# A change to a kernel

A Trainium2 kernel in raw Bass. Each change is traced through the code before it is run; then its result is given, and at the end why.

## The inputs

The reference program's inputs, by name, type and shape:

~~~text
x: float32 [16, 512, 128]
adj: float32 [512, 512]
L0_gnn_alpha_train: float32 [512]
L0_gnn_w: float32 [128, 128]
L0_gnn_d: float32 [128]
L0_gnn_fc_in_w: float32 [128, 128]
L0_gnn_fc_in_b: float32 [128]
L1_gnn_W1: float32 [128, 128]
L1_gnn_b1: float32 [128]
L1_gnn_W2: float32 [128, 128]
L1_gnn_b2: float32 [128]
~~~

## The kernel

This version passes the check below. Parts that the changes do not touch are left out, as marked.

~~~python
import math
import numpy as np
import concourse.bass as bass
from concourse import mybir
from contextlib import ExitStack
F32 = mybir.dt.float32
ALU = mybir.AluOpType
ACT = mybir.ActivationFunctionType
AX = mybir.AxisListType
P = 128
N = 512
T = N // P
D = 128
B = 16
C = B * D
STEPS = 8
BINOMIAL = [[math.comb(n, i) for i in range(STEPS + 1)] for n in range(STEPS + 1)]
DT = 1.0 / STEPS
LEAF = 16
LEVELS = [32, 64, 128, 256, 512]
EPS = 2.0 ** -24
LN_EPS = 1e-5
TINY = 1e-34
BIG = 1024.0
CHUNKS = 24
SWEEPS = 4
SMALLEST_SQUARE = 1e-36
STEEPEST = 1e18
CHAIN = 8
PANEL = 16
SPARK = 1e-16
STEP3 = 3
EULER_GROUPS = 127
EULER_UNITS = 551
STREAMS = {4: (2, 3, 5), 3: (2, 2, 4), 2: (0, 0, 1), 1: (0, 0, 0)}
BY_TENSOR = 5
NEWTON = 9
INV = 7
def shape_constants():
    p = np.arange(P)
    k = (np.arange(T)[None, :] * P + p[:, None])[:, :, None]
    c = np.arange(N)[None, None, :]
    q = np.arange(P)
    sib = np.zeros((P, INV, P))
    for s in range(INV):
        w = 1 << s
        sib[:, s] = (p[:, None] // (2 * w) == q[None] // (2 * w)) & (p[:, None] // w != q[None] // w)
    return {
        "c_ident": np.concatenate([np.eye(P), np.eye(P)[:, :1]], 1),
        "c_before": (c < k).reshape(P, T * N),
        "c_notafter": (BIG * (c <= k)).reshape(P, T * N),
        "c_iota": np.broadcast_to(np.arange(N)[None], (P, N)),
        "c_leaf": (c[:, 0] // LEAF == p[:, None]),
        "c_base": np.stack([(k[:, :, 0] // b) * b for b in LEVELS], 1).reshape(P, len(LEVELS) * T),
        "c_own": np.stack([(p[:, None] // b == q[None] // b) for b in LEVELS[:2]], 1).reshape(P, 2 * P),
        "c_sib": sib.reshape(P, INV * P),
        "c_upper": (q[None] > p[:, None]),
        "c_lower": (q[None] < p[:, None]),
        "c_eye": np.broadcast_to(np.stack([np.eye(LEAF), np.eye(LEAF)[::-1]]).reshape(1, 2 * LEAF * LEAF), (P, 2 * LEAF * LEAF)),
    }
class Chain:
    def __init__(self, eng, sem):
        self.eng, self.sem, self.n = eng, sem, 0
    def __call__(self, ins):
        self.post(ins)
        self.sync()
    def post(self, ins):
        ins.then_inc(self.sem, 1)
        self.n += 1
    def sync(self):
        self.eng.wait_ge(self.sem, self.n)
    def mark(self, ins):
        self.post(ins)
        return self.n
    def wait(self, number):
        self.eng.wait_ge(self.sem, number)
    def restart(self):
        self.sync()
        self.eng.sem_clear(self.sem)
        self.n = 0
def take(eng, sem):
    eng.wait_ge(sem, 1)
    eng.sem_clear(sem)
def wide(ap, n):
    return ap.unsqueeze(2).broadcast_to([ap.shape[0], ap.shape[1], n])
def eig_gnn(nc, x, adj, alpha, w, d, fcw, fcb, W1, b1, W2, b2, consts, out, stop=99):
    ctx = ExitStack()
    with ctx:
        def sb(name, shape):
            return ctx.enter_context(nc.sbuf_tensor(name, shape, F32))
        def sem(name):
            return ctx.enter_context(nc.semaphore(name))
        ps = [ctx.enter_context(nc.psum_tensor(f"ps{i}", [P, N], F32)) for i in range(8)]
        ident = sb("ident", [P, P + 1])
        iota = sb("iota", [P, N])
        G = sb("G", [P, STEPS, P])
# ... lines 97 to 102 left out
        before = sb("before", [P, T, N])
# ... lines 104 to 123 left out
        A = sb("A", [P, T, N])
        AsT = sb("AsT", [P, T, N])
        UR = sb("UR", [P, 2 * T * N])
        U = UR[:, 0:T * N].rearrange("p (t n) -> p t n", t=T)
# ... lines 128 to 130 left out
        m1 = sb("m1", [P, T, N])
# ... lines 132 to 137 left out
        NL = N // LEAF
# ... lines 139 to 145 left out
        roots = qspace[:, 512:512 + 9 * LEAF].rearrange("p (k a b) -> p k a b", k=3, a=3)
# ... lines 147 to 233 left out
        merge_chain = sem("merge_chain")
# ... lines 235 to 278 left out
        couplings_z_ready = sem("couplings_z_ready")
        z_rows_ready = sem("z_rows_ready")
        permutation_ready = sem("permutation_ready")
        sorted_rows_ready = sem("sorted_rows_ready")
        sorted_vectors_ready = sem("sorted_vectors_ready")
        z_squares_ready = sem("z_squares_ready")
        z_roots_ready = sem("z_roots_ready")
        basis_ready = sem("basis_ready")
        basis_transposed = sem("basis_transposed")
        basis_t_stored = sem("basis_t_stored")
        square_lengths_ready = sem("square_lengths_ready")
        lengths_ready = sem("lengths_ready")
        coefficients_ready = sem("coefficients_ready")
        coefficients_transposed = sem("coefficients_transposed")
        coefficients_t_stored = sem("coefficients_t_stored")
        new_vectors_ready = sem("new_vectors_ready")
        new_vectors_stored = sem("new_vectors_stored")
        BF16 = mybir.dt.bfloat16
        lanes = sb("lanes", [P, 42, T])
        split = ctx.enter_context(nc.sbuf_tensor("split", [P, 4, 2 * T], BF16))
        blocks = sb("blocks", [P, 6, N // LEVELS[0]])
        rows = [hT[:, i * 540:i * 540 + N + 2] for i in range(15)]
        perm16 = h[:, 1, 0:T * N // 2].bitcast(BF16).rearrange("p (t n) -> p t n", t=T)
        inv = h[:, 0, :].rearrange("p (t n) -> p t n", t=T)
        prod = h[:, 2, 0:N]
        m2w = h[:, 3, :].rearrange("p (t n) -> p t n", t=T)
        U_row = h[:, 2, N:2 * N]
        own_m = h[:, 2, 2 * N:2 * N + 3 * P].rearrange("p (a b) -> p a b", a=3)
        NPART = 3
        m1w = m1[:, :, :].rearrange("p t n -> p (t n)")
        lnv = sb("lnv", [P, 4, B])
# ... lines 310 to 315 left out
        def windows(b):
            wl = max(b, P)
            return [(w, wl, range(w // P, (w + wl) // P)) for w in range(0, N, wl)]
        def window(b, j):
            wl = max(b, P)
            w0 = j * P // wl * wl
            return slice(w0, w0 + wl)
        def while_leaves_left(eng, more, ready, sweep, after=None):
            left = eng.alloc_register("leaves_left")
            eng.wait_ge(ready, 1)
            eng.sem_clear(ready)
            with eng.Fori(0, CHUNKS):
                eng.reg_load(left, more[0:1, 0:1].bitcast(mybir.dt.int32))
                with eng.If_ne(left, 0):
                    with eng.Fori(0, SWEEPS):
                        sweep()
                    if after:
                        after()
                    take(eng, ready)
        NOTE = small[:, 23:24]
        S0, RN, Q, RQ, HK, RB, SG, GT, GZ, INVB, NINVB, U1, TMP, P0, BETAQ, RB0, HAL = (small[:, i:i + 1] for i in range(17))
        NA, CY = small[:, 44:49], small[:, 50:52]
        XN, N2, AL = (NA[:, i:i + 1] for i in (2, 3, 4))
        corr, y, z, ucN, tcol, y0, acorr, yq = (c4[:, i, :] for i in range(8))
        MB, SPART, MBS = small[:, 32:33], small[:, 33:34], small[:, 34:36]
# ... lines 341 to 343 left out
        def tiles_on(k):
            return slice((k + 1) // P, T)
        def window_of(k):
            tp = (k + 1) // P
            return tp, T - tp, (k + 1) % P
        def panels():
            for kb in range(PANEL, N - 1, PANEL):
                tp, n_on, pp = window_of(kb)
                if kb + 3 + n_on < N - 1:
                    yield kb, tp, n_on
# ... lines 354 to 358 left out
        def panel_stage(k):
            kb = k - k % PANEL
            if kb in panel_at and k - kb < 3 + panel_at[kb][2]:
                return (kb, k - kb) + panel_at[kb]
            return None
        def column_of(k, tiles, s):
            return pairs[:, tiles, k, s]
# ... lines 366 to 384 left out
        def euler_units(k):
            return units_of[k]
        def product_by_tensor(k):
            return window_of(k)[1] == 1 or BY_TENSOR <= window_of(k)[1]
# ... lines 389 to 401 left out
        def place_leaf(eng, b):
            p0 = (b % per) * LEAF
            eng.dma_start(Vt[p0:p0 + LEAF, b // per, b * LEAF:(b + 1) * LEAF], Zq[b:b + 1, :, :]).then_inc(leaves_placed, 16)
        @block.sync
        def _(sp):
            sp.dma_start(m1[:, :, :], adj.rearrange("(j p) n -> p j n", p=P)).then_inc(adj_loaded, 16)
            sp.dma_start(ident[:, :], consts["c_ident"]).then_inc(tables_loaded, 16)
            sp.dma_start(lower[:, :], consts["c_lower"]).then_inc(tables_loaded, 16)
# ... lines 410 to 450 left out
        def _(pe):
# ... lines 452 to 464 left out
            def spread(bank, column, t=0):
                for j in range(t, T):
                    last = nc.tensor.transpose(bank[:, j * P:(j + 1) * P], column[:, j:j + 1].broadcast_to([P, P]),
                                               ident[:, 0:P])
                return last
            pe.wait_ge(inverse_roots_ready, 1)
            spread(ps[0], c4[:, 10, :]).then_inc(inverse_roots_row_ready, 1)
            def euler():
# ... lines 473 to 493 left out
                nc.tensor.matmul(ps[6 + n % 2][:, tile(0)], wTd[:, :], wT[:, :], start=True, stop=False)
                nc.tensor.matmul(ps[6 + n % 2][:, tile(0)], ident[:, 0:P], cI[:, :], start=False, stop=True).then_inc(euler_ready, 1)
                n += 1
                yield
# ... lines 498 to 597 left out
            def reflected_product(k):
                tp, n_on, pp = window_of(k)
                if n_on >= 2:
                    pe.wait_ge(z_ready, k + 1)
                    nc.tensor.matmul(ps[4][:, 64:65], ones[:, :], SPART, start=True, stop=True).then_inc(s_ready, 1)
                else:
                    pe.wait_ge(zq_ready, k + 1)
                    nc.tensor.matmul(ps[4][:, 64:66], z[:, 0:1].broadcast_to([P, P]), flat[:, tp, 2 * k:2 * k + 4:3],
                                     start=True, stop=True).then_inc(s_ready, 1)
            def keep_clock(halves):
                for _ in range(halves):
                    nc.tensor.matmul(ps[1][:, 0:2 * P].rearrange("p (a d) -> p a d", a=2), ident[:, 0:P],
                                     ident[:, 0:P].unsqueeze(1).broadcast_to([P, 2, P]), start=True, stop=True)
# ... lines 611 to 620 left out
                def pivot_row():
                    if npend:
                        pe.wait_ge(r_ready, k)
                        nc.tensor.matmul(ps[4][:, 0:2 * npend], over(one), flat[:, tp, 2 * first:2 * k],
                                         start=True, stop=True).then_inc(pivot_row_ready, 1)
# ... lines 626 to 716 left out
            def count_left():
                take(pe, left_ready)
                nc.tensor.matmul(ps[0][0:1, 0:1], qs[:, 8:9], ones[0:NL, 0:1], start=True, stop=True).then_inc(left_summed, 1)
# ... lines 720 to 863 left out
        def _(pool):
# ... lines 865 to 881 left out
            def preparations():
                pool.wait_ge(weights_loaded, 16 * 8)
                ts(dcol[:, :], dcol[:, :], 0.0, 1.0, ALU.max, ALU.min).then_inc(constants_ready, 1)
                pool.wait_ge(gate_ready, 1)
                yield
# ... lines 887 to 934 left out
            def products():
                z.post(tt(zcos[:, :, :], Zr[:, :, :], over_rows(cos_r), ALU.mult))
                z(nc.gpsimd.tensor_copy(znsin[:, :, :], over_rows(nsin_r)))
                tt(zsin[:, :, :], Zr[:, :, :], over_rows(nsin_r), ALU.mult).then_inc(products_ready, 1)
            def finish_rotations():
                take(pool, carry_ready)
                z(tt(Zr[:, :, 1:LEAF], carry[:, :, 1:LEAF], over_rows(cos_r)[:, :, 0:LEAF - 1], ALU.mult))
                z.post(tt(Zr[:, :, 1:LEAF], Zr[:, :, 1:LEAF], zsin[:, :, 0:LEAF - 1], ALU.subtract))
                z(nc.gpsimd.tensor_copy(Zr[:, :, 0:1], carry[:, :, 0:1]))
                z.restart()
            def sweep():
                finish_rotations()
                nc.gpsimd.tensor_copy(rots[0:1, 2, LEAF - 1:LEAF], rots[0:1, 0, LEAF - 1:LEAF]).then_inc(rotations_applied, 1)
                take(pool, rotations_ready)
                products()
# ... lines 950 to 955 left out
        def _(act):
            def layernorm_scalar(done):
                for j in range(T):
                    act.wait_ge(centred_ready, done + j + 1)
                    nc.scalar.activation(m1w[:, :], hT[:, j * C:(j + 1) * C] if done else h[:, j, :],
                                         ACT.Square).then_inc(squares_ready, 1)
                    act.wait_ge(variances_ready, done + j + 1)
                    nc.scalar.activation(lnv[:, 1, :], lnv[:, 0, :], ACT.Sqrt).then_inc(deviations_ready, 1)
            act.wait_ge(alpha_loaded, 16)
            nc.scalar.activation(c4[:, 13, :], al4[:, :], ACT.Exp, scale=-1.0).then_inc(gate_exp_ready, 1)
            act.wait_ge(degrees_ready, 1)
            nc.scalar.activation(c4[:, 9, :], c4[:, 8, :], ACT.Sqrt).then_inc(degree_roots_ready, 1)
            def euler():
                n = 0
# ... lines 970 to 1049 left out
            for k in range(N - 1):
# ... lines 1051 to 1060 left out
                act.wait_ge(dots_ready, k + 1)
                nc.scalar.activation(S0, ps[2][:, 2 * npend + 1:2 * npend + 2], ACT.Sqrt).then_inc(root_ready, 1)
                if npend:
                    nc.scalar.activation(NA, ps[2][:, 2 * npend - 2:2 * npend + 3], ACT.Copy).then_inc(root_ready, 1)
# ... lines 1065 to 1117 left out
            def sweep():
                take(act, shift_square_ready)
                nc.scalar.activation(qs[:, 1:2], qs[:, 0:1], ACT.Sqrt).then_inc(shift_root_ready, 1)
                take(act, pair_square_ready)
                nc.scalar.activation(qs[:, 3:4], qs[:, 2:3], ACT.Sqrt).then_inc(pair_root_ready, 1)
                take(act, sweep_squares_ready)
                nc.scalar.activation(roots[:, 1, :, :], roots[:, 0, :, :], ACT.Sqrt).then_inc(sweep_roots_ready, 1)
            while_leaves_left(act, more_a, more_a_ready, sweep)
            act.wait_ge(vt_zeroed, 1)
            act.wait_ge(leaf_vectors_ready, 1)
            for b in range(1, NL, 2):
                place_leaf(act, b)
            if stop <= 3:
                return
            for li, b in enumerate(LEVELS):
                act.wait_ge(z_squares_ready, li + 1)
                nc.scalar.activation(rows[9][:, 1:N + 1], rows[4][:, 1:N + 1], ACT.Sqrt).then_inc(z_roots_ready, 1)
                act.wait_ge(basis_transposed, li + 1)
                for i in range(T):
                    win = window(b, i)
                    last = nc.scalar.activation(m3[:, i, win], ps[i][:, win], ACT.Copy)
                last.then_inc(basis_t_stored, 1)
                act.wait_ge(square_lengths_ready, li + 1)
                nc.scalar.activation(lanes[:, 30, :], lanes[:, 29, :], ACT.Sqrt).then_inc(lengths_ready, 1)
                act.wait_ge(coefficients_transposed, li + 1)
                for i in range(T):
                    win = window(b, i)
                    last = nc.scalar.activation(A[:, i, win], ps[4 + i][:, win], ACT.Copy)
                last.then_inc(coefficients_t_stored, 1)
                act.wait_ge(new_vectors_ready, li + 1)
                for j in range(T):
                    win = window(b, j)
                    last = nc.scalar.activation(Vt[:, j, win], ps[j][:, win], ACT.Copy)
                last.then_inc(new_vectors_stored, 1)
            if stop <= 4:
# ... lines 1153 to 1173 left out
        def _(dve):
# ... lines 1175 to 1189 left out
            c(ts(pos, deg, 0.0, None, ALU.is_gt))
            ts(dmx, deg, TINY, None, ALU.max).then_inc(degrees_ready, 1)
            dve.wait_ge(degree_roots_ready, 1)
            c(nc.vector.reciprocal(dis, dsq))
# ... lines 1194 to 1224 left out
            def sums(out, tiles, n_on, first, npend, bank, space):
                swapped = bank[:, 0:2 * npend].rearrange("p (l s) -> p l s", s=2)[:, :, ::-1]
                if n_on == 1:
                    return h_.mark(stt(out=space[:, 0:2 * npend].rearrange("p (l s) -> p l s", s=2),
                                       in0=pairs[:, T - 1, first:first + npend, :], scalar=1.0, in1=swapped,
                                       op0=ALU.mult, op1=ALU.mult, accum_out=out[:, 0:1])), None
                mine = space[:, 0:n_on * 2 * npend]
                return h_.mark(tt(mine.rearrange("p (t l s) -> p t l s", t=n_on, s=2), pairs[:, tiles, first:first + npend, :],
                                  swapped.unsqueeze(1).broadcast_to([P, n_on, npend, 2]), ALU.mult)), mine
            def reduced(out, products, n_on):
                number, mine = products
                if n_on == 1:
                    return number
                h_.wait(number)
                return h_.mark(nc.vector.tensor_reduce(out[:, 0:n_on], mine.rearrange("p (t l) -> p t l", t=n_on), AX.X, ALU.add))
            def next_reflected(k):
# ... lines 1241 to 1245 left out
                if npend:
                    dve.wait_ge(pivot_row_ready, k)
                    h_.wait(reduced(acorr, sums(acorr, on, n_on, first, npend, ps[4], am[:, 192:384]), n_on))
                    h_(tt(a1, mat[:, on, k + 1], acorr[:, here], ALU.add))
                else:
# ... lines 1251 to 1257 left out
                if n_on > 1:
                    dve.wait_ge(zq_ready, k + 1)
                    dve.wait_ge(u_ready, k + 1)
                    stt(out=am[:, 508:508 + n_on], in0=column_of(k, on, 1), scalar=1.0, in1=column_of(k, on, 0),
                        op0=ALU.mult, op1=ALU.mult, accum_out=SPART).then_inc(z_ready, 1)
            narrow_from = next(k for k in range(N) if window_of(k)[1] == 1)
            state = {"panel": 0, "added": 0}
            def householder(k):
# ... lines 1266 to 1298 left out
                inverse = h_.mark(nc.vector.reciprocal(RB0, S0))
                h_.wait(inverse)
                dve.wait_ge(root_ready, 2 * k + 2)
                has_rn = h_.mark(stt(out=RN, in0=N2, scalar=RB0, in1=S0, op0=ALU.mult, op1=ALU.add))
                if k:
                    tb, nb, _ = window_of(k - 1)
                    dve.wait_ge(s_ready, k)
                    has_hk = h_.mark(ts(HK, ps[4][:, 64:65], RQ, -0.5, ALU.mult, ALU.mult))
                    h_.wait(has_hk)
                    has_fix = h_.mark(stt(out=ps[2][:, 2 * npend - 1:2 * npend], in0=NA[:, 0:1], scalar=HK,
                                          in1=NA[:, 1:2] if nb > 1 else ps[4][:, 65:66], op0=ALU.mult, op1=ALU.add))
# ... lines 1310 to 1312 left out
                if npend and not final:
                    dve.wait_ge(r_ready, k)
                    h_.wait(has_fix)
                    products = sums(corr, on, n_on, first, npend, ps[2], am[:, 0:192])
                h_.wait(has_rn)
                has_rb = h_.mark(nc.vector.reciprocal(RB, RN))
                if npend and not final:
# ... lines 1320 to 1322 left out
                if wide_now:
                    h_.wait(has_rb)
                    dve.wait_ge(signs_ready, 3 * k + 2)
                    stt(out=INVB, in0=P0, scalar=8.0, in1=RB, op0=ALU.mult, op1=ALU.mult).then_inc(invb_ready, 1)
                if not final:
# ... lines 1328 to 1330 left out
                    if npend:
                        h_.wait(has_corr)
                        if not wide_now:
                            dve.wait_ge(y0_ready, by_tensor[k])
# ... lines 1335 to 1338 left out
                if wide_now:
# ... lines 1340 to 1342 left out
                    stt(out=am[:, 504:504 + n_on], in0=y[:, here], scalar=1.0, in1=x_now,
                        op0=ALU.mult, op1=ALU.mult, accum_out=CY[:, 0:1]).then_inc(y_ready, 1)
                    h_.wait(has_q)
                    nc.vector.reciprocal(RQ, Q).then_inc(rq_ready, 1)
                    has_ninvb = h_.mark(stt(out=NINVB, in0=P0, scalar=-8.0, in1=RB, op0=ALU.mult, op1=ALU.mult))
                    ts(beta, RN, P0, 2.0, ALU.mult, ALU.mult).then_inc(beta_ready, 1)
# ... lines 1349 to 1351 left out
                else:
                    dve.wait_ge(signs_ready, 3 * k + 2)
                    h_.wait(has_rb)
                    has_ninvb = h_.mark(stt(out=NINVB, in0=P0, scalar=-8.0, in1=RB, op0=ALU.mult, op1=ALU.mult))
                    ts(beta, RN, P0, 2.0, ALU.mult, ALU.mult).then_inc(beta_ready, 1)
                    if final:
                        return
                    h_.wait(has_q)
                    nc.vector.reciprocal(RQ, Q).then_inc(rq_ready, 1)
                    masks = lower[:, pp:pp + 2][:, ::-1]
                    h_.wait(has_ninvb)
                    has_mb = h_.mark(tt(MBS, masks, NINVB.broadcast_to([P, 2]), ALU.mult))
                    dve.wait_ge(rq_ready, k + 1)
                    dve.wait_ge(x_ready, k + 1)
                    stt(out=ucN[:, 0:2], in0=x_now[:, 0:1].broadcast_to([P, 2]), scalar=RQ, in1=masks,
                        op0=ALU.mult, op1=ALU.mult).then_inc(ucn_ready, 1)
                    h_.wait(has_mb)
                    dve.wait_ge(y_done, k + 1)
                    has_tcol = h_.mark(stt(out=tcol[:, 0:2], in0=MBS, scalar=y[:, 0:1], in1=sparks[:, (k + 2) % P, :],
                                           op0=ALU.mult, op1=ALU.subtract))
                dve.wait_ge(cy_ready, k + 1)
                h_.wait(has_ninvb)
                has_tmp = h_.mark(stt(out=TMP, in0=NINVB, scalar=ps[3][:, 8:9], in1=ps[3][:, 9:10], op0=ALU.mult, op1=ALU.add))
                h_.wait(has_tmp)
                dve.wait_ge(ucn_ready, k + 1)
                if not wide_now:
# ... lines 1378 to 1432 left out
            def magnitude(out, x):
                return nc.vector.scalar_tensor_tensor(out=out, in0=x, scalar=-1.0, in1=x, op0=ALU.mult, op1=ALU.max)
            U32 = mybir.dt.uint32
            R = NL
# ... lines 1437 to 1456 left out
            LEFT, REV, FWD, RF = S1(8), S1(9), S1(10), S1(11)
# ... lines 1458 to 1460 left out
            D_, E_ = Dq[:, 0:LEAF], Eq[:, 0:LEAF]
# ... lines 1462 to 1472 left out
            W_ = lambda i: qw[:, i, :]
# ... lines 1474 to 1476 left out
            V_ = lambda i: qv[:, i, 1:LEAF + 1]
            NEXT = lambda i: qv[:, i, 2:LEAF + 2]
            PREV = lambda i: qv[:, i, 0:LEAF]
# ... lines 1480 to 1483 left out
            XR, ROOTS, HALVES = roots[:, 0, :, :], roots[:, 1, :, :], roots[:, 2, :, :]
# ... lines 1485 to 1501 left out
            def picked(acc, arr, onehot, scratch):
                q.post(stt(out=scratch, in0=arr, scalar=1.0, in1=onehot, op0=ALU.mult, op1=ALU.mult, accum_out=acc))
            DL, _, EL, DL1, DIF, E4, _, SG1, SG2, DEN, TWO, NTWO, MR = (S1(i) for i in range(12, 25))
            NSIG = S1(25)
# ... lines 1506 to 1583 left out
            def pivots():
                for n, i in enumerate(range(LEAF - 2, -1, -1)):
                    inverse = q.mark(nc.vector.reciprocal(at(TV, i + 1), at(QV if n else AV, i + 1)))
                    two_by_two(2 * n)
                    q.wait(inverse)
                    pivot = q.mark(stt(out=at(QV, i), in0=at(TV, i + 1), scalar=at(NB, i), in1=at(AV, i),
                                       op0=ALU.mult, op1=ALU.add))
                    two_by_two(2 * n + 1)
                    q.wait(pivot)
            def sweep():
# ... lines 1594 to 1663 left out
                q(tt(XR[:, 2, :], XR[:, 2, :], PREV(BQ), ALU.add))
                ts(XR, XR, TINY, None, ALU.max).then_inc(sweep_squares_ready, 1)
                q(nc.vector.copy_predicated(V_(GN), wm(ohl), NSIG.broadcast_to([R, LEAF])))
                q.post(tt(V_(DN), V_(GAM), V_(GN), ALU.subtract))
# ... lines 1668 to 1688 left out
            def count_left():
                nc.vector.tensor_copy(S1(62), S1(61)).then_inc(left_ready, 1)
                take(dve, left_summed)
                nc.vector.tensor_copy(more_a[:, :], ps[0][0:1, 0:1]).then_inc(more_a_ready, 1)
                nc.vector.tensor_copy(more_g[:, :], ps[0][0:1, 0:1]).then_inc(more_g_ready, 1)
                nc.vector.tensor_copy(more_p[:, :], ps[0][0:1, 0:1]).then_inc(more_p_ready, 1)
                nc.vector.tensor_copy(more_d[:, :], ps[0][0:1, 0:1]).then_inc(more_d_ready, 1)
# ... lines 1696 to 1702 left out
            L = lambda i: lanes[:, i, :]
# ... lines 1704 to 1707 left out
            def own_value(dst, src):
                for j in range(T):
                    g.post(stt(out=junk[:, j * P:(j + 1) * P], in0=src[:, j * P:(j + 1) * P], scalar=1.0,
                               in1=ident[:, 0:P], op0=ALU.mult, op1=ALU.mult, accum_out=dst[:, j:j + 1]))
                g.sync()
            sg, ae2, u = qrow, am[:, 0:N], U_row
            ORG = small[:, 20:21]
            OWN, LOWOWN, OWNPEN = own_m[:, 0, :], own_m[:, 1, :], own_m[:, 2, :]
# ... lines 1716 to 1728 left out
            CHANGED = small[:, 28:29]
            changed = dve.alloc_register("changed")
            for li, b in enumerate(LEVELS):
# ... lines 1732 to 1735 left out
                if li:
                    dve.wait_ge(new_vectors_stored, li)
                g(nc.vector.memset(u[:, :], 0.0))
                g.post(nc.vector.memset(u[:, cut], 1.0))
# ... lines 1740 to 1746 left out
                nc.vector.tensor_copy(NOTE, ones[:, 0:1]).then_inc(couplings_z_ready, 1)
                dve.wait_ge(z_rows_ready, li + 1)
                bl, bz, tol, tol2 = blk(0), blk(1), blk(2), blk(3)
                zr, az, f1r, keyr = row(0), row(1), row(2), row(3)
# ... lines 1751 to 1794 left out
                nc.vector.tensor_copy(NOTE, ones[:, 0:1]).then_inc(permutation_ready, 1)
                dve.wait_ge(sorted_rows_ready, li + 1)
                zs, ds, z2, zz, w, fl, cc, pv, tau = (row(i) for i in (0, 1, 2, 4, 5, 6, 7, 8, 9))
                t1, t2, dp, rz, kp = (row(i) for i in (10, 11, 12, 13, 14))
# ... lines 1799 to 1811 left out
                def close_pairs(which):
                    g.post(tt(t1, ds, before_of(12), ALU.subtract))
                    g(tt(t2, z2, before_of(4), ALU.add))
                    g.post(tt(t1, t1, t1, ALU.mult))
                    g(tt(t2, t2, t2, ALU.mult))
                    g.post(tt(t1, t1, z2, ALU.mult))
                    g(tt(each(t2), each(t2), wide(tol2, b), ALU.mult))
                    g(tt(t1, t1, before_of(4), ALU.mult))
                    g(tt(t1, t1, t2, ALU.is_le))
                    g(tt(which, t1, pv, ALU.mult))
                def rotate_pairs():
                    g.post(nc.vector.tensor_tensor_scan(zz, fl, z2, 0.0, ALU.mult, ALU.add))
                    g(nc.vector.tensor_tensor_scan(w, fl, zd, 0.0, ALU.mult, ALU.add))
                    g(nc.vector.reciprocal(rz, zz))
                    g(tt(t1, w, rz, ALU.mult))
                    g(tt(t1, t1, ds, ALU.subtract))
                    g(tt(t1, t1, fl, ALU.mult))
                    g(tt(dp, t1, ds, ALU.add))
                    close_pairs(newfl)
                    g(tt(t1, newfl, fl, ALU.not_equal))
                    g(nc.vector.tensor_reduce(CHANGED, t1, AX.X, ALU.max))
# ... lines 1833 to 1841 left out
                nc.vector.tensor_copy(NOTE, ones[:, 0:1]).then_inc(z_squares_ready, 1)
                dve.wait_ge(z_roots_ready, li + 1)
                zsig, nss = row(5), row(8)
                g.post(tt(rz, tau, rz, ALU.mult))
# ... lines 1846 to 1853 left out
                g(tt(nss, t1, rz, ALU.mult))
                dve.wait_ge(sorted_vectors_ready, li + 1)
                scan = inv[:, 0, :]
                for r in range(T):
# ... lines 1858 to 1890 left out
                    g(nc.vector.tensor_copy(each(t1), wide(rho, b)))
                    own_value(rho4, t1)
                else:
                    for j in range(T):
                        q_ = j * P // b
                        g.post(nc.vector.tensor_copy(rho4[:, j:j + 1], ae2[:, q_ * b + b // 2 - 1:q_ * b + b // 2]))
                for j in range(T):
                    win = window(b, j)
                    g.post(nc.vector.tensor_reduce(s24[:, j:j + 1], zf2[:, win], AX.X, ALU.add))
                    g(tt(m1[:, j, win], dpen[:, win], notafter[:, j, win], ALU.add))
                    g(nc.vector.tensor_reduce(nxt4[:, j:j + 1], m1[:, j, win], AX.X, ALU.min))
                last4, nlast, g4, h4, org4, t4, lo, hi, gR, gL = (L(i) for i in range(14, 24))
                F, Fp, a_, bb, H, Hp, neg, npos, q16, x1 = (L(i) for i in (24, 25, 26, 27, 28, 29, 30, 31, 32, 33))
                right, nright, nact, sum1, sum2, far, x2, rhoH = (L(i) for i in range(34, 42))
                g(ts(last4, nxt4, BIG / 2, None, ALU.is_gt))
                g.post(ts(nlast, last4, -1.0, 1.0, ALU.mult, ALU.add))
                g(tt(g4, nxt4, d4, ALU.subtract))
                g.post(tt(x1, rho4, s24, ALU.mult))
                g(tt(g4, g4, nlast, ALU.mult))
                g.post(ts(nact, act4, -1.0, 1.0, ALU.mult, ALU.add))
                g(tt(x1, x1, last4, ALU.mult))
                g(tt(g4, g4, x1, ALU.add))
                g(tt(g4, g4, act4, ALU.mult))
                g(tt(g4, g4, nact, ALU.add))
                g(ts(h4, g4, 0.5, None, ALU.mult))
                wl = max(b, P)
                Dm = A[:, :, 0:wl]
                Rm = inv[:, :, 0:wl]
                def shifted(origin):
                    g(stt(out=far, in0=nact, scalar=-BIG / 3, in1=origin, op0=ALU.mult, op1=ALU.add))
                    for j in range(T):
                        win = window(b, j)
                        g.post(stt(out=Dm[:, j, :], in0=dall[:, win], scalar=far[:, j:j + 1], in1=pen[:, win],
                                   op0=ALU.subtract, op1=ALU.add))
                    g.sync()
                def secular(at, slope, meanwhile=lambda: None):
                    g(tt(Rm, Dm, wide(at, wl), ALU.subtract))
                    g(nc.vector.reciprocal(Rm, Rm))
                    for j in range(T):
                        g.post(stt(out=m2w[:, j, 0:wl], in0=Rm[:, j, :], scalar=1.0, in1=zf2[:, window(b, j)],
                                   op0=ALU.mult, op1=ALU.mult, accum_out=sum1[:, j:j + 1]))
                    has_sum1 = g.n
                    meanwhile()
                    if slope:
                        g.wait(has_sum1)
                        for j in range(T):
                            g.post(stt(out=m1[:, j, 0:wl], in0=Rm[:, j, :], scalar=1.0, in1=m2w[:, j, 0:wl],
                                       op0=ALU.mult, op1=ALU.mult, accum_out=sum2[:, j:j + 1]))
                    g.sync()
                    if not slope:
                        g(tt(F, sum1, rho4, ALU.mult))
                        g(ts(F, F, 1.0, None, ALU.add))
                shifted(d4)
                secular(h4, False)
                g(ts(neg, F, 0.0, None, ALU.is_lt))
                g(tt(x1, nlast, act4, ALU.mult))
                g(tt(right, neg, x1, ALU.mult))
                g.post(ts(nright, right, -1.0, 1.0, ALU.mult, ALU.add))
                g(tt(neg, neg, right, ALU.subtract))
                g.post(tt(org4, right, nxt4, ALU.mult))
                g(tt(x1, nright, d4, ALU.mult))
                g.post(tt(org4, org4, x1, ALU.add))
                g(tt(neg, neg, right, ALU.subtract))
                g.post(tt(gR, right, g4, ALU.mult))
                g.post(tt(gL, nright, g4, ALU.mult))
                g(tt(lo, h4, neg, ALU.mult))
                g.post(tt(hi, lo, h4, ALU.add))
                g(stt(out=t4, in0=h4, scalar=0.5, in1=lo, op0=ALU.mult, op1=ALU.add))
                shifted(org4)
                g(tt(gL, gL, nlast, ALU.mult))
                g(tt(gL, gL, last4, ALU.add))
                def distances():
                    g.post(tt(a_, t4, gR, ALU.add))
                    g(tt(bb, t4, nlast, ALU.mult))
                    g.post(tt(bb, gL, bb, ALU.subtract))
                    g(tt(x2, a_, nlast, ALU.mult))
                    g.post(tt(H, a_, bb, ALU.mult))
                    g(tt(x2, bb, x2, ALU.subtract))
                    g(tt(rhoH, H, rho4, ALU.mult))
                for n in range(NEWTON):
                    secular(t4, True, distances)
                    has_f = g.mark(tt(F, sum1, rho4, ALU.mult))
                    g.post(tt(Fp, sum2, rhoH, ALU.mult))
                    g.wait(has_f)
                    g(ts(F, F, 1.0, None, ALU.add))
                    has_slope = g.mark(tt(x1, x2, F, ALU.mult))
                    g.post(tt(H, H, F, ALU.mult))
                    g.wait(has_slope)
                    has_slope = g.mark(tt(Hp, x1, Fp, ALU.add))
                    g.post(ts(neg, F, 0.0, None, ALU.is_lt))
                    has_side = g.mark(ts(npos, F, 0.0, None, ALU.is_ge))
                    g.wait(has_slope)
                    has_inverse = g.mark(nc.vector.reciprocal(Hp, Hp))
                    g.wait(has_side)
                    g.post(nc.vector.copy_predicated(lo, neg.bitcast(U32), t4))
                    has_bounds = g.mark(nc.vector.copy_predicated(hi, npos.bitcast(U32), t4))
                    g.wait(has_inverse)
                    has_move = g.mark(tt(x1, H, Hp, ALU.mult))
                    g.wait(has_bounds)
                    has_gap = g.mark(tt(q16, hi, lo, ALU.subtract))
                    g.wait(has_move)
                    g.post(tt(x1, t4, x1, ALU.subtract))
                    g.wait(has_gap)
                    g.post(stt(out=neg, in0=q16, scalar=1.0 / 16, in1=neg, op0=ALU.mult, op1=ALU.mult))
                    g(stt(out=npos, in0=q16, scalar=1.0 / 16, in1=npos, op0=ALU.mult, op1=ALU.mult))
                    g.post(tt(neg, hi, neg, ALU.subtract))
                    g(tt(npos, lo, npos, ALU.add))
                    g(tt(x1, x1, neg, ALU.min))
                    g(tt(t4, x1, npos, ALU.max))
                g(tt(x1, t4, act4, ALU.mult))
                g(tt(lam[:, :], org4, x1, ALU.add))
                g(tt(Rm, Dm, wide(x1, wl), ALU.subtract))
                g(nc.vector.reciprocal(Rm, Rm))
                for j in range(T):
                    win = window(b, j)
                    g(tt(m1[:, j, win], Rm[:, j, :], zsig[:, win], ALU.mult))
                    g.post(stt(out=m2w[:, j, 0:wl], in0=m1[:, j, win], scalar=1.0, in1=m1[:, j, win],
                               op0=ALU.mult, op1=ALU.mult, accum_out=sum1[:, j:j + 1]))
                g.sync()
                ts(L(29), sum1, TINY, None, ALU.max).then_inc(square_lengths_ready, 1)
                dve.wait_ge(lengths_ready, li + 1)
                g(nc.vector.reciprocal(sum2, L(30)))
                g(tt(sum2, sum2, act4, ALU.mult))
# ... lines 2014 to 2074 left out
_INS = ["x", "adj", "L0_gnn_alpha_train", "L0_gnn_w", "L0_gnn_d", "L0_gnn_fc_in_w", "L0_gnn_fc_in_b",
        "L1_gnn_W1", "L1_gnn_b1", "L1_gnn_W2", "L1_gnn_b2"]
STOP = 99
def kernel(**inputs):
# ... lines 2079 to 2082 left out
    for name in _INS:
        a = np.ascontiguousarray(inputs[name])
        arrays[f"in_{name}"] = a
        args.append(nc.dram_tensor(f"in_{name}", a.shape, mybir.dt.from_np(a.dtype), kind="ExternalInput").ap())
    for name, table in shape_constants().items():
        a = np.ascontiguousarray(table, dtype=np.float32)
        arrays[name] = a
        consts[name] = nc.dram_tensor(name, a.shape, F32, kind="ExternalInput").ap()
    out = nc.dram_tensor("out_0", (B, N, D), F32, kind="ExternalOutput").ap()
# ... lines 2092 to 2095 left out
~~~

## The check

Each version is built for the chip and then run in the instruction-level simulator with its race detector on. The run must end, and the outputs must be finite and agree with the reference within bounds. A version can fail by a data race, a semaphore race, a deadlock, NaN or inf, wrong values, a read of memory that it has not written, or a refusal by the build. The simulator fills memory that was never written with NaN and refuses most reads of bytes that still belong to an earlier tile.

## Change 1, to the kernel above

~~~diff
--- before.py
+++ after.py
@@ -34,7 +34,8 @@
 EULER_UNITS = 551
 STREAMS = {4: (2, 3, 5), 3: (2, 2, 4), 2: (0, 0, 1), 1: (0, 0, 0)}
 BY_TENSOR = 5
-NEWTON = 9
+NEWTON = 5
+SAFE = 2.0 ** -12
 INV = 7
 def shape_constants():
     p = np.arange(P)
@@ -288,13 +289,15 @@
         basis_t_stored = sem("basis_t_stored")
         square_lengths_ready = sem("square_lengths_ready")
         lengths_ready = sem("lengths_ready")
+        discriminant_ready = sem("discriminant_ready")
+        discriminant_root_ready = sem("discriminant_root_ready")
         coefficients_ready = sem("coefficients_ready")
         coefficients_transposed = sem("coefficients_transposed")
         coefficients_t_stored = sem("coefficients_t_stored")
         new_vectors_ready = sem("new_vectors_ready")
         new_vectors_stored = sem("new_vectors_stored")
         BF16 = mybir.dt.bfloat16
-        lanes = sb("lanes", [P, 42, T])
+        lanes = sb("lanes", [P, 48, T])
         split = ctx.enter_context(nc.sbuf_tensor("split", [P, 4, 2 * T], BF16))
         blocks = sb("blocks", [P, 6, N // LEVELS[0]])
         rows = [hT[:, i * 540:i * 540 + N + 2] for i in range(15)]
@@ -1137,6 +1140,9 @@
                     win = window(b, i)
                     last = nc.scalar.activation(m3[:, i, win], ps[i][:, win], ACT.Copy)
                 last.then_inc(basis_t_stored, 1)
+                for n in range(NEWTON + 1):
+                    act.wait_ge(discriminant_ready, li * (NEWTON + 1) + n + 1)
+                    nc.scalar.activation(lanes[:, 43, :], lanes[:, 42, :], ACT.Sqrt).then_inc(discriminant_root_ready, 1)
                 act.wait_ge(square_lengths_ready, li + 1)
                 nc.scalar.activation(lanes[:, 30, :], lanes[:, 29, :], ACT.Sqrt).then_inc(lengths_ready, 1)
                 act.wait_ge(coefficients_transposed, li + 1)
@@ -1900,9 +1906,11 @@
                     g(tt(m1[:, j, win], dpen[:, win], notafter[:, j, win], ALU.add))
                     g(nc.vector.tensor_reduce(nxt4[:, j:j + 1], m1[:, j, win], AX.X, ALU.min))
                 last4, nlast, g4, h4, org4, t4, lo, hi, gR, gL = (L(i) for i in range(14, 24))
-                F, Fp, a_, bb, H, Hp, neg, npos, q16, x1 = (L(i) for i in (24, 25, 26, 27, 28, 29, 30, 31, 32, 33))
-                right, nright, nact, sum1, sum2, far, x2, rhoH = (L(i) for i in range(34, 42))
+                val, slp, a_, bb, H, signed, neg, npos, q16, x1 = (L(i) for i in (24, 25, 26, 27, 28, 29, 30, 31, 32, 33))
+                right, nright, nact, sum1, sum2, far, x2, sum3 = (L(i) for i in range(34, 42))
+                disc, root, way, side, cut_l, cut_h = (L(i) for i in range(42, 48))
                 g(ts(last4, nxt4, BIG / 2, None, ALU.is_gt))
+                g.post(ts(way, last4, -2.0, 1.0, ALU.mult, ALU.add))
                 g.post(ts(nlast, last4, -1.0, 1.0, ALU.mult, ALU.add))
                 g(tt(g4, nxt4, d4, ALU.subtract))
                 g.post(tt(x1, rho4, s24, ALU.mult))
@@ -1923,80 +1931,96 @@
                         g.post(stt(out=Dm[:, j, :], in0=dall[:, win], scalar=far[:, j:j + 1], in1=pen[:, win],
                                    op0=ALU.subtract, op1=ALU.add))
                     g.sync()
-                def secular(at, slope, meanwhile=lambda: None):
+                def secular(at, left, right_gap, keep_bounds):
                     g(tt(Rm, Dm, wide(at, wl), ALU.subtract))
                     g(nc.vector.reciprocal(Rm, Rm))
                     for j in range(T):
-                        g.post(stt(out=m2w[:, j, 0:wl], in0=Rm[:, j, :], scalar=1.0, in1=zf2[:, window(b, j)],
+                        g.post(stt(out=m2w[:, j, 0:wl], in0=Rm[:, j, :], scalar=rho4[:, j:j + 1], in1=zf2[:, window(b, j)],
                                    op0=ALU.mult, op1=ALU.mult, accum_out=sum1[:, j:j + 1]))
                     has_sum1 = g.n
-                    meanwhile()
-                    if slope:
-                        g.wait(has_sum1)
-                        for j in range(T):
-                            g.post(stt(out=m1[:, j, 0:wl], in0=Rm[:, j, :], scalar=1.0, in1=m2w[:, j, 0:wl],
-                                       op0=ALU.mult, op1=ALU.mult, accum_out=sum2[:, j:j + 1]))
+                    g.post(tt(bb, at, way, ALU.mult))
+                    if left is not None:
+                        g.post(tt(a_, at, left, ALU.add))
+                    to_left = at if left is None else a_
+                    has_ends = g.n
+                    g.wait(has_sum1)
+                    for j in range(T):
+                        g.post(stt(out=m1[:, j, 0:wl], in0=Rm[:, j, :], scalar=1.0, in1=m2w[:, j, 0:wl],
+                                   op0=ALU.mult, op1=ALU.mult, accum_out=sum2[:, j:j + 1]))
+                    has_sum2 = g.n
+                    g.wait(has_ends)
+                    has_side = g.mark(ts(neg, sum1, -1.0, None, ALU.is_lt))
+                    g.post(ts(npos, sum1, -1.0, None, ALU.is_ge))
+                    g.post(tt(bb, right_gap, bb, ALU.subtract))
+                    has_left = g.mark(tt(x2, to_left, way, ALU.mult))
+                    g.wait(has_sum2)
+                    for j in range(T):
+                        g.post(stt(out=m1[:, j, 0:wl], in0=Rm[:, j, :], scalar=1.0, in1=m1[:, j, 0:wl],
+                                   op0=ALU.mult, op1=ALU.mult, accum_out=sum3[:, j:j + 1]))
+                    has_sum3 = g.n
+                    g.wait(has_left)
+                    g.post(tt(H, to_left, bb, ALU.mult))
+                    has_distances = g.mark(tt(x2, bb, x2, ALU.subtract))
+                    g.wait(has_side)
+                    if keep_bounds:
+                        g.post(nc.vector.copy_predicated(lo, neg.bitcast(U32), at))
+                        has_bounds = g.mark(nc.vector.copy_predicated(hi, npos.bitcast(U32), at))
+                    g.wait(has_distances)
+                    g.post(stt(out=val, in0=sum1, scalar=1.0, in1=H, op0=ALU.add, op1=ALU.mult))
+                    g.post(stt(out=slp, in0=sum1, scalar=1.0, in1=x2, op0=ALU.add, op1=ALU.mult))
+                    g.post(tt(x1, H, sum2, ALU.mult))
+                    has_products = g.mark(tt(x2, x2, sum2, ALU.mult))
+                    g.wait(has_sum3)
+                    g.post(tt(sum3, H, sum3, ALU.mult))
+                    g.wait(has_products)
+                    has_slope = g.mark(tt(slp, slp, x1, ALU.add))
+                    g.post(stt(out=signed, in0=sum1, scalar=1.0, in1=way, op0=ALU.add, op1=ALU.mult))
                     g.sync()
-                    if not slope:
-                        g(tt(F, sum1, rho4, ALU.mult))
-                        g(ts(F, F, 1.0, None, ALU.add))
+                    g(tt(x2, x2, sum3, ALU.add))
+                    g.post(tt(x1, slp, slp, ALU.mult))
+                    g(tt(x2, signed, x2, ALU.subtract))
+                    g(stt(out=x2, in0=val, scalar=4.0, in1=x2, op0=ALU.mult, op1=ALU.mult))
+                    g(tt(x1, x1, x2, ALU.add))
+                    ts(disc, x1, 0.0, None, ALU.max).then_inc(discriminant_ready, 1)
+                def moved(at, roots):
+                    dve.wait_ge(discriminant_root_ready, roots)
+                    g(tt(x1, slp, root, ALU.add))
+                    g(ts(x1, x1, TINY, None, ALU.max))
+                    g(nc.vector.reciprocal(x1, x1))
+                    g(tt(x1, val, x1, ALU.mult))
+                    g(stt(out=x1, in0=x1, scalar=-2.0, in1=at, op0=ALU.mult, op1=ALU.add))
+                roots_so_far = li * (NEWTON + 1)
                 shifted(d4)
-                secular(h4, False)
-                g(ts(neg, F, 0.0, None, ALU.is_lt))
-                g(tt(x1, nlast, act4, ALU.mult))
-                g(tt(right, neg, x1, ALU.mult))
+                secular(h4, None, g4, False)
+                g(tt(side, nlast, act4, ALU.mult))
+                g(tt(right, neg, side, ALU.mult))
                 g.post(ts(nright, right, -1.0, 1.0, ALU.mult, ALU.add))
                 g(tt(neg, neg, right, ALU.subtract))
                 g.post(tt(org4, right, nxt4, ALU.mult))
-                g(tt(x1, nright, d4, ALU.mult))
-                g.post(tt(org4, org4, x1, ALU.add))
+                g(tt(side, nright, d4, ALU.mult))
+                g.post(tt(org4, org4, side, ALU.add))
                 g(tt(neg, neg, right, ALU.subtract))
                 g.post(tt(gR, right, g4, ALU.mult))
                 g.post(tt(gL, nright, g4, ALU.mult))
                 g(tt(lo, h4, neg, ALU.mult))
-                g.post(tt(hi, lo, h4, ALU.add))
-                g(stt(out=t4, in0=h4, scalar=0.5, in1=lo, op0=ALU.mult, op1=ALU.add))
+                g(tt(hi, lo, h4, ALU.add))
+                g.post(stt(out=cut_l, in0=h4, scalar=SAFE, in1=lo, op0=ALU.mult, op1=ALU.add))
+                g(stt(out=cut_h, in0=h4, scalar=-SAFE, in1=hi, op0=ALU.mult, op1=ALU.add))
                 shifted(org4)
-                g(tt(gL, gL, nlast, ALU.mult))
-                g(tt(gL, gL, last4, ALU.add))
-                def distances():
-                    g.post(tt(a_, t4, gR, ALU.add))
-                    g(tt(bb, t4, nlast, ALU.mult))
-                    g.post(tt(bb, gL, bb, ALU.subtract))
-                    g(tt(x2, a_, nlast, ALU.mult))
-                    g.post(tt(H, a_, bb, ALU.mult))
-                    g(tt(x2, bb, x2, ALU.subtract))
-                    g(tt(rhoH, H, rho4, ALU.mult))
+                moved(h4, roots_so_far + 1)
+                g(tt(x1, x1, gR, ALU.subtract))
+                g(tt(x1, x1, cut_h, ALU.min))
+                g(tt(t4, x1, cut_l, ALU.max))
                 for n in range(NEWTON):
-                    secular(t4, True, distances)
-                    has_f = g.mark(tt(F, sum1, rho4, ALU.mult))
-                    g.post(tt(Fp, sum2, rhoH, ALU.mult))
-                    g.wait(has_f)
-                    g(ts(F, F, 1.0, None, ALU.add))
-                    has_slope = g.mark(tt(x1, x2, F, ALU.mult))
-                    g.post(tt(H, H, F, ALU.mult))
-                    g.wait(has_slope)
-                    has_slope = g.mark(tt(Hp, x1, Fp, ALU.add))
-                    g.post(ts(neg, F, 0.0, None, ALU.is_lt))
-                    has_side = g.mark(ts(npos, F, 0.0, None, ALU.is_ge))
-                    g.wait(has_slope)
-                    has_inverse = g.mark(nc.vector.reciprocal(Hp, Hp))
-                    g.wait(has_side)
-                    g.post(nc.vector.copy_predicated(lo, neg.bitcast(U32), t4))
-                    has_bounds = g.mark(nc.vector.copy_predicated(hi, npos.bitcast(U32), t4))
-                    g.wait(has_inverse)
-                    has_move = g.mark(tt(x1, H, Hp, ALU.mult))
-                    g.wait(has_bounds)
-                    has_gap = g.mark(tt(q16, hi, lo, ALU.subtract))
-                    g.wait(has_move)
-                    g.post(tt(x1, t4, x1, ALU.subtract))
-                    g.wait(has_gap)
-                    g.post(stt(out=neg, in0=q16, scalar=1.0 / 16, in1=neg, op0=ALU.mult, op1=ALU.mult))
-                    g(stt(out=npos, in0=q16, scalar=1.0 / 16, in1=npos, op0=ALU.mult, op1=ALU.mult))
-                    g.post(tt(neg, hi, neg, ALU.subtract))
-                    g(tt(npos, lo, npos, ALU.add))
-                    g(tt(x1, x1, neg, ALU.min))
-                    g(tt(t4, x1, npos, ALU.max))
+                    secular(t4, gR, gL, True)
+                    g(tt(q16, hi, lo, ALU.subtract))
+                    g.post(stt(out=neg, in0=q16, scalar=SAFE, in1=neg, op0=ALU.mult, op1=ALU.mult))
+                    g(stt(out=npos, in0=q16, scalar=SAFE, in1=npos, op0=ALU.mult, op1=ALU.mult))
+                    g.post(tt(cut_h, hi, neg, ALU.subtract))
+                    g.post(tt(cut_l, lo, npos, ALU.add))
+                    moved(t4, roots_so_far + n + 2)
+                    g(tt(x1, x1, cut_h, ALU.min))
+                    g(tt(t4, x1, cut_l, ALU.max))
                 g(tt(x1, t4, act4, ALU.mult))
                 g(tt(lam[:, :], org4, x1, ALU.add))
                 g(tt(Rm, Dm, wide(x1, wl), ALU.subtract))
~~~

### Trace

1. The diff, hunk by hunk.
- Constants: `NEWTON` goes from 9 to 5 and `SAFE = 2**-12` is added.
- Semaphores: `discriminant_ready` and `discriminant_root_ready` are added. `lanes` grows from 42 to 48 rows of T=4 floats, 96 bytes per partition.
- ScalarE, per level: six waits on `discriminant_ready`, each with a Sqrt from lane 42 to lane 43, between the `basis_t_stored` and `square_lengths_ready` work.
- VectorE names: lanes 24 to 47 are renamed or added (`val`, `slp`, `signed`, `sum3`, `disc`, `root`, `way`, `side`, `cut_l`, `cut_h`), and `way` is computed.
- `secular`: it gains a third sum and a discriminant. `moved` is new.
- First step and loop: both are rewritten around these, with new clamps. No PSUM bank is touched.

2. Lane numbers. `range(24,34)` gives ten names, `range(34,42)` eight and `range(42,48)` six. The highest is 47, inside 48. `disc` is 42 and `root` is 43, the same rows that ScalarE reads and writes. Lane 29 is now `signed`, and lane 29 is later the output of `ts(L(29), sum1, ...)`. The last read of `signed` is a `g(...)` call, so it has finished by then.

3. Semaphore counts. At level li ScalarE waits for `li*6+n+1`, n=0..5: level 0 gives 1..6, level 2 gives 13..18, level 4 gives 25..30. VectorE increments once per `secular` call, and there is one first call plus five in the loop, so six. VectorE waits `roots_so_far+1`, then `roots_so_far+n+2` for n=0..4, so +2..+6. At level 4 the last wait is 24+6=30. Both sides match, only one engine increments each semaphore, and neither is cleared.

4. Can ScalarE be stuck ahead of the first discriminant? Before its six waits it needs `basis_transposed >= li+1`. If the basis were published only after the secular loop, both engines would wait for ever. The lines that publish the basis are left out. What is printed: `scan = inv[:, 0, :]` starts vector work after `sorted_vectors_ready` and before `Rm = inv[:, :, 0:wl]` reuses the same bytes, which puts the basis work ahead of the loop. The printed lines show no cycle.

5. Is lane 43 overwritten while it is read? ScalarE writes `root` for call n+1 only after the `disc` increment of that call. Between those, VectorE ran `g(tt(x1, slp, root, ALU.add))` with its wait. `disc` is rewritten only after VectorE waited for the previous root, so the Sqrt has read it. `ts(disc, x1, ...)` is not on the `g` chain, yet `x1` is first rewritten in `moved` after the root wait, which implies that `disc` finished. The first-step code between them uses `side`, and the loop uses `q16`, `neg`, `npos` and the cuts. None touches `x1` or `disc`.

6. Orders inside `secular`, T=4.
- `Rm` and its reciprocal are waited. Four posts write `sum1` and `m2w`, then `bb`, and `a_` when `left` exists.
- `has_sum1` is waited before `m2w` is read for `m1` and `sum2`. `has_ends` precedes the reads of `sum1`, `bb` and `a_`.
- `has_sum2` precedes the in-place `m1` pass. Each instruction there reads and writes the same elements one for one.
- `has_left` follows the `bb` update, so `H` and `x2` read finished values. `has_side` precedes both predicated copies, and `has_distances` precedes `val` and `slp`.
- `has_products` precedes `slp + x1`, and `has_sum3` precedes `H*sum3`. The final `g.sync()` covers `signed`, `sum3` and the bounds, so an unused `has_bounds` costs nothing.

7. One write follows a read with no wait: `slp` is posted reading `x2`, and `x2 = x2*sum2` is posted two instructions later. Is that a race? It is write after read on one engine. The Trainium skill (VectorE) describes the DRAIN as the next op not starting until the pipe empties, and its warning concerns a read after a write. By the page, the first has likely consumed its inputs by the time the second op writes; whether the detector accepts the pair stays a doubt. Every read after write here has a wait.

8. First use. In the first call `left` is None, `a_` is unread, and `to_left` is `h4`. `way` was posted before many `g` calls. `lo` and `hi` are not touched with `keep_bounds` False and are written before the loop. `cut_l` and `cut_h` read `lo` and `hi` after waits.

9. The algebra. With F = 1+sum1, F'=sum2 and F''=2·sum3, take v=F·H. For an inner interval H=a(g−a), H'=g−2a and H''=−2. `way`=1 gives `bb`=g−a and `x2`=bb−a, correct. For the last root `way`=−1 gives bb=g+a, H'=g+2a and H''=+2, also correct. Half of v'' is −F·way+H'·sum2+H·sum3. The code forms slp²+4·val·(signed−H'·sum2−H·sum3), which is the discriminant. The move at−2·val/(slp+root) is the proper root.

10. The removed `gL` lines made the last lane's gap 1. The new formula uses `gL`=g4·nright=g4 there, consistent with step 9. For a right origin gR=g4 and gL=0: a_=t4+g4, bb=−t4, correct.

11. Bounds. With F≥0 at the middle: neg=0, lo=0, hi=h4. With F<0 and a right origin: neg=1−1−1=−1, lo=−h4, hi=0. Last lane with F<0: lo=h4, hi=2·h4. The first move subtracts gR, which translates it to the new origin. In the loop, the side just moved is unclamped and the far side keeps a `SAFE` share of the interval.

12. Does anything overflow? `disc` is clamped at 0 before Sqrt. The denominator is clamped at 1e-34, so the reciprocal is 1e34 and a `val` of order one stays finite before the min and max. The risk is sum3 ~ rho·z²/δ³. Near a root by a weak pole δ is about rho·z²; with z² of 1e-14 that gives 1e28, finite. Two bad clamped steps into a gap of 1e-7 would give δ near 6e-15 and could overflow. For that the denominator must cancel twice. When slp is negative with val negative, v'' is normally positive, so disc exceeds slp² and the step goes the right way. Inactive lanes sit about 341 from the poles and shrink to about 2^-72, harmless.

13. Accuracy. The step uses value, slope and curvature, so convergence is cubic. One start plus five steps from the middle suffices against nine slower ones. The final `x1`, `lam` and `Rm` use is unchanged.

14. Legality. `rho4[:, j:j+1]` is a `[P,1]` fp32 scalar, written before the function runs. The masks are 1.0 or 0.0 bitcast for the predicated copies, as the copy needs. The ScalarE operand is SBUF to SBUF.

15. Weighing. No certain fault appears. The riskiest new access is VectorE's read of `root`, closed by `dve.wait_ge(discriminant_root_ready, roots)`. Remaining doubt lies in overflow of the cubic sum, in hidden lines that might use removed names, and in the read-then-write on `x2`. The forecast is a pass.

Verdict before the run: it passes the check (chance of passing: 81 in 100).

### Result

The version passed the check. It also gave the right result on a Trainium2 chip.

## Why change 1 passed

A near version failed with a data race:

~~~text
RaceCondition: Single-core race (core 0)
READ(lanes) without proper synchronization with prior op WRITE(lanes) which is DVE instruction #18458, but this READ is only synchronized with DVE instructions through #18457.
Prior Instruction I-57547 : DVE TensorTensor out=[dt.float32@lanes_set+108:[[192, 128], [1, 4]]] in=[dt.float32@lanes_set+68:[[192, 128], [1, 4]], dt.float32@lanes_set+60:[[192, 128], [1, 4]]] op=AluOpType.mult  update:S[merge_chain]++1
Current Instruction I-57555 : DVE TensorTensor out=[dt.float32@lanes_set+108:[[192, 128], [1, 4]]] in=[dt.float32@lanes_set+92:[[192, 128], [1, 4]], dt.float32@lanes_set+108:[[192, 128], [1, 4]]] op=AluOpType.subtract  update:S[merge_chain]++1
~~~

From that version to this one (the hunks that bear on the fault; 4 others are left out):

~~~diff
--- before.py
+++ after.py
@@ -1939,8 +1939,9 @@
                                    op0=ALU.mult, op1=ALU.mult, accum_out=sum1[:, j:j + 1]))
                     has_sum1 = g.n
-                    g.post(tt(bb, at, nlast, ALU.mult))
+                    g.post(tt(bb, at, way, ALU.mult))
                     if left is not None:
                         g.post(tt(a_, at, left, ALU.add))
                     to_left = at if left is None else a_
+                    has_ends = g.n
                     g.wait(has_sum1)
                     for j in range(T):
@@ -1948,8 +1949,9 @@
                                    op0=ALU.mult, op1=ALU.mult, accum_out=sum2[:, j:j + 1]))
                     has_sum2 = g.n
+                    g.wait(has_ends)
                     has_side = g.mark(ts(neg, sum1, -1.0, None, ALU.is_lt))
                     g.post(ts(npos, sum1, -1.0, None, ALU.is_ge))
                     g.post(tt(bb, right_gap, bb, ALU.subtract))
-                    has_left = g.mark(tt(x2, to_left, nlast, ALU.mult))
+                    has_left = g.mark(tt(x2, to_left, way, ALU.mult))
                     g.wait(has_sum2)
                     for j in range(T):
~~~

The riskiest place is `bb` in `secular`. The message reports it in the first call, where `left` is None and `a_` is not written, but the missing wait would leave `bb` uncovered in every call. `bb` is written after `has_sum1 = g.n`, so `g.wait(has_sum1)` does not cover it. It is then read by `tt(bb, right_gap, bb, ALU.subtract)`.

The passing version records `has_ends = g.n` after the `bb` and optional `a_` posts. It runs `g.wait(has_ends)` before that read.

The near version lacks both lines. Its message names the pair: element offset 108, at T = 4 elements a lane, is lane 27, `bb`. I-57547 multiplies lanes 17 and 15 (`h4`, `nlast`), the first call. I-57555 subtracts `bb` from lane 23, `gL`. The write is DVE #18458 and the read is synchronised only through #18457, the last `sum1` post.

Seven instructions fit between them: the wait, four `sum2` posts and the two sign tests. None is a wait covering `bb`.

The deciding rule behind the message: on VectorE a read needs a wait or an explicit drain that covers its own engine's prior write. The Trainium skill's VectorE page agrees, saying that DRAIN does not make a read after a write safe. In the changed version the chip result was also right.

The discriminant handshake holds by counts: six increments and six waits per level.

The trace in hindsight. The forecast was right. Step 6 decided it: `has_ends` precedes the `bb` read. It credits `has_side` for both copies, though that marks only `neg`; `npos` is covered by `g.wait(has_left)`, whose count is higher and which also runs before the copies.

False steps:
- Step 11, "the side just moved is unclamped": with F<0, `cut_l` is `lo` itself, so `t4` is still held at `lo`, only without a margin.
- Step 12, "about 2^-72": the lower limit starts at 0.5·2^-12 = 2^-13 and shrinks by 2^-12 five times, giving 2^-73.

Step 4 rested on left-out basis lines, and steps 12 and 13 on guesses about signs and convergence. The pass settles the deadlock, overflow and accuracy doubts for the tested inputs.

To carry over. When a saved chain count stands in for a wait, check that every value posted after the count was taken and read later, such as `bb` here, is covered by a later count, in the calls with the optional post and in the call that skips it.
